# A change to a kernel

A Trainium2 kernel in raw Bass. Each change is traced through the code before it is run; then its result is given, and at the end why.

## The inputs

The reference program's inputs, by name, type and shape:

~~~text
x: float32 [4, 256, 128]
ctx_1024: float32 [4, 1601, 128]
mask_Bx1xSxS2_if1: int32 [4, 1, 256, 1601]
L0_xattn_Wqkv: float32 [384, 128]
L0_xattn_Wout: float32 [128, 128]
L0_xattn_b_out: float32 [128]
L0_xattn_Wgate: float32 [128, 128]
L0_xattn_b_gate: float32 [128]
L0_xattn_gamma: float32 [128]
L0_xattn_beta: float32 [128]
L0_ffn_weight: float32 [128, 128]
L0_ffn_aux_weight1: float32 [128, 128]
L0_ffn_aux_weight2: float32 [128, 128]
L0_ffn_bias: float32 [128]
L1_xattn_wq: float32 [128, 128]
L1_xattn_bq: float32 [128]
L1_xattn_wk: float32 [128, 128]
L1_xattn_bk: float32 [128]
L1_xattn_wv: float32 [128, 128]
L1_xattn_bv: float32 [128]
L1_xattn_wo: float32 [128, 128]
L1_xattn_bo: float32 [128]
L1_ffn_gate_W: float32 [128, 8]
L1_ffn_gate_b: float32 [8]
L1_ffn_expert_W: float32 [8, 128, 128]
L1_ffn_expert_b: float32 [8, 128]
~~~

## The kernel

This version passes the check below. Parts that the changes do not touch are left out, as marked.

~~~python
from contextlib import ExitStack, contextmanager
import concourse.bass as bass
from concourse import mybir
import numpy as np
NB, SQ, SK, D = 4, 256, 1601, 128
H, HD = 16, 8
E = 8
NT = NB * SQ
# ... lines 9 to 14 stand in the diff
BASIS, WIN = 128, 12
TERMS = [(0, 0), (0, 1), (1, 0), (1, 1), (0, 2), (2, 0)]
# ... lines 17 to 39 left out
def stage(nc, G, carried=()):
# ... lines 41 to 48 left out
CHUNKS = [(0, 1), (1, 5), (5, 9), (9, KT)]
NC = len(CHUNKS)
CHUNK_KEYS = [(TS * t0, min(TS * t1, SK)) for t0, t1 in CHUNKS]
LOW, HIGH = 6, 7
EPS = 1e-5
KEY_STEPS = [1 + (t1 - t0 + 1) // 2 for t0, t1 in CHUNKS]
COLUMNS = ("b_out", "b_gate", "b_ffn", "bq", "bk", "bv", "bo")
class SideBanks:
# ... lines 57 to 59 left out
    def fill(self, bank, *what):
        self.fillings[bank] += 1
        self.number[(bank, *what)] = self.fillings[bank]
# ... lines 63 to 94 stand in the diff
    kst, qst, ident, ones_mean = G["k_side"], G["q_side"], G["ident"], G["ones_mean"]
    UB, NJ = KT * NG, 2 * NB
    with ExitStack() as ctx:
        def sb(name, shape, dt=F32):
            return ctx.enter_context(nc.sbuf_tensor(name, shape, dt))
# ... lines 100 to 114 left out
        x, xn, att = sb("x", [128, NT]), sb("xn", [128, NT]), sb("att", [128, NT])
        qp = sb("q_parts", [128, 3, NT], BF16)
        power = sb("power", [128, 16])
# ... lines 118 to 127 left out
        col = {n: late["columns"][:, i:i + 1] for i, n in enumerate(COLUMNS)}
# ... lines 129 to 135 left out
        xst, xmv = sb("x_stats", [128, XT, 6]), sb("x_mean_var", [128, XT, 2])
        rab = sb("x_rstd", [128, XT, 2])
# ... lines 138 to 144 stand in the diff
        v1s = sb("v1", [128, 2, 4, H, VC])
        with ExitStack() as tables:
            k_cos, k_sin = (tables.enter_context(nc.sbuf_tensor(n, [128, SK], F32)) for n in ("k_cos_sb", "k_sin_sb"))
# ... lines 148 to 153 left out
        ecmp, etie = sb("compare", [128, TT, E, E]), sb("ties", [128, TT, E, E])
        comb_t = sb("comb_t", [E, SQ])
# ... lines 156 to 165 stand in the diff
        k0_out, k1_out, v1_out = ([sem(f"{a}_out{s}") for s in range(2)] for a in ("k0", "k1", "v1"))
        (ones_set, power_set, stats_set, values_set, x_stats, x_aggr, x_var, x_pow, spread, qa_ps, qa_scaled, xq_ready, rot_a, rot_b,
         q_full, q_hi, q_rest, q_mid, q_lo, plus, w_scaled) = (sem(n) for n in (
            "ones_set", "power_set", "stats_set", "values_set", "x_stats", "x_aggr", "x_var", "x_pow", "x_spread", "qa_ps", "qa_scaled",
            "xq_ready", "q_cosd", "q_sind", "q_full", "q_hi", "q_rest", "q_mid", "q_lo", "residual_added", "w_scaled"))
        (bn_done, aggr_done, var_done, rs_ready, cn_ready, r_spread, k0_full, hi0, rest0, mid0, lo0, rest1, mid1, lo1) = (sem(n) for n in (
            "bn_done", "aggr_done", "var_done", "rs_ready", "cn_ready", "r_spread", "k0_full", "hi0", "rest0", "mid0", "lo0",
# ... lines 173 to 184 left out
        GATE_STEPS = 17
        block = ctx.enter_context(nc.Block())
        def chunk_before(b, n, back):
            return divmod(NC * b + n - back, NC)
        def rows_of(t):
            return LAST if t == KT - 1 else TS
# ... lines 191 to 197 stand in the diff
                n = side.fill(bank, *what)
                if n > 1:
                    pe.wait_ge(seen[bank], n - 1)
            def beta_products():
                pe.wait_ge(w0_in, 48)
# ... lines 203 to 205 left out
                pe.wait_ge(wvg_in, 16)
# ... lines 207 to 212 left out
            def spread_x(bank, at, tiles, which):
# ... lines 214 to 217 left out
            def spread_rstd(bank, n):
                for t in range(*CHUNKS[n]):
                    r = rows_of(t)
                    at = TS * (t - CHUNKS[n][0])
# ... lines 222 to 224 left out
            def first_queries():
                pe.wait_ge(x_in, 16)
# ... lines 227 to 230 left out
            def other_queries(k):
                pe.wait_ge(xq_ready, k + 1)
                if k == 0:
                    for i, bank in enumerate((LOW, HIGH)):
# ... lines 235 to 241 left out
            def centre_x(k):
                pe.wait_ge(xrest_in, 16)
                fill(LOW, "xn", k)
                pe.matmul(ps[:, LOW, :], centre[:], x[:, 512 * k:512 * k + 512], start=True, stop=True).then_inc(made[LOW], 1)
# ... lines 246 to 254 stand in the diff
                if k == 0:
                    pe.wait_ge(cn_ready, NC * b + n + 1)
                    fill(LOW, "k0", b, n)
                    pe.matmul(ps[:, LOW, 0:w], w0c[:, 2, :], cn[:, k_0:k_1], start=True, stop=True).then_inc(made[LOW], 1)
# ... lines 259 to 265 stand in the diff
                        last = pe.matmul(ps[0:r, bank, 2 * D * i:2 * D * i + 2 * D], ct[:, TS * t:TS * t + r],
                                         wvv.rearrange("p l d -> p (l d)"), start=True, stop=True)
                    last.then_inc(made[bank], 1)
            def sample(j, c):
                if c == 0:
                    if j:
                        pe.wait_ge(gaps_in[1], 32)
                    pe.wait_ge(q_in, QL * (j + 1))
                    if j < NB:
                        pe.wait_ge(k_in[0], QL * (j + 1))
                    else:
                        pe.wait_ge(k1_in, QL * (j - NB + 1))
                for bank in (LOW, HIGH):
                    fill(bank, "sample", j, c)
                for h in range(H8):
                    for half, bank in enumerate((LOW, HIGH)):
# ... lines 282 to 293 left out
            def scores(u):
# ... lines 295 to 297 left out
                at = slice(TS * t, TS * t + width)
                if u >= 2:
                    pe.wait_ge(probs_ready, u - 1)
                if u % UB == 0:
                    pe.wait_ge(shift_in, 32 * (j + 1))
# ... lines 303 to 341 left out
            def fold_weights(k):
                if k == 0:
                    pe.wait_ge(late_in, 16 * N_LATE)
                    pe.wait_ge(seen[LOW], side.of(LOW, "betas"))
                    fill(LOW, "fold")
                    pe.matmul(ps[:, LOW, 0:1], late["wout"][:], beta_cols[:, 4:5], start=True, stop=True)
                    pe.matmul(ps[:, LOW, 1:2], late["L1_wo"][:], col["bv"], start=True, stop=True)
                    pe.matmul(ps[:, LOW, 128:256], late["wout_t"][:], late["wgate"][:], start=True, stop=True)
                    pe.matmul(ps[:, LOW, 256:384], late["ffn_a1t"][:], late["ffn_a2"][:], start=True, stop=True)\
                      .then_inc(made[LOW], 1)
                else:
                    pe.wait_ge(folds, 1)
                    pe.wait_ge(seen[LOW], side.of(LOW, "fold"))
                    fill(HIGH, "fold")
                    pe.matmul(ps[:, HIGH, 0:1], late["wgate"][:], folded[:, 0:1], start=True, stop=True)
                    pe.matmul(ps[:, HIGH, 128:256], late["ffn_wt"][:], w_a12[:], start=True, stop=True).then_inc(made[HIGH], 1)
# ... lines 358 to 479 left out
            pe.wait_ge(rs_ready, 3)
# ... lines 481 to 487 left out
            pe.wait_ge(const_in, 48)
# ... lines 489 to 496 left out
            for u in range(0, NJ * UB, 2):
                j, pair = u // UB, u % UB // 2
                for w in (u + 2, u + 3):
                    if w < NJ * UB:
# ... lines 501 to 505 left out
            pick(NJ - 1)
# ... lines 507 to 510 left out
            pe.transpose(ps[0:1, LOW, 0:128], least[:], ident[:]).then_inc(made[LOW], 1)
            for k in range(4, 9):
# ... lines 513 to 527 stand in the diff
                for n in range(NC):
                    load_turned_chunk(b, n)
            def load_turned_chunk(b, n):
# ... lines 531 to 542 stand in the diff
                sp.wait_ge(lo0, c + 1)
                if n == 0 and b > 1:
                    sp.wait_ge(scores_ready, UB * (b - 1))
                for r, (_, part) in enumerate(TERMS):
                    sp.dma_start(kst[r::HD, b % 2, :, k_0:k_1], kp0[:, s, part, 0:k_1 - k_0]).then_inc(k_in[n], 16)
            def store_keys(b, n):
                c, s = NC * b + n, n % 2
                (t0, t1), (k_0, k_1) = CHUNKS[n], CHUNK_KEYS[n]
                sp.dma_start(G["k_dram"][0, b, :, :, k_0:k_1], kp0[:, s, :, 0:k_1 - k_0]).then_inc(k0_out[s], 16)
                bank, _ = last_values(n)
                sp.wait_ge(seen[bank], side.of(bank, "v", b, n))
                sp.dma_start(G["v_dram"][1, b, :, t0:t1], v1s[:, s, 0:t1 - t0]).then_inc(v1_out[s], 16)
                sp.wait_ge(lo1, c + 1)
                sp.dma_start(G["k_dram"][1, b, :, :, k_0:k_1], kp1[:, s, :, 0:k_1 - k_0]).then_inc(k1_out[s], 16)
                if n == NC - 1:
                    sp.dma_start(G["v_dram"][0, b], v[:, b % 2]).then_inc(v0_out, 16)
            def load_queries_of(j):
                if j < NB:
                    sp.wait_ge(q_lo, 1 if j == 0 else 2)
                else:
                    sp.wait_ge(q1_lo, j - NB + 1)
                if j > 1:
                    sp.wait_ge(scores_ready, UB * (j - 1))
                    sp.wait_ge(q_in, QL * j)
                for r, (part, _) in enumerate(TERMS):
                    sp.dma_start(qst[r::HD, j % 2, :, :], qp[:, part, columns(j % NB)]).then_inc(q_in, 16)
            def load_second(j):
                b = j - NB
                if b == 0:
                    for s in range(2):
                        for out in (k1_out, v1_out):
                            sp.wait_ge(out[s], 16 * NB * NC // 2)
                    sp.wait_ge(v0_out, 16 * NB)
                else:
                    sp.wait_ge(k1_in, QL * b)
                load_keys(sp, G, 1, b, j % 2, k1_in)
                sp.wait_ge(probs_used, UB * (j - 1))
                if b:
                    sp.wait_ge(v1_in, 16 * b)
                sp.dma_start(v[:, j % 2], G["v_dram"][1, b]).then_inc(v1_in, 16)
            def load_shift(j):
                sp.wait_ge(seen[LOW], side.of(LOW, "maxima", j))
                for half in range(2):
                    row = HALF * half + SHIFT_ROW
                    sp.dma_start(qst[row:row + 1, j % 2, :, :], shift[H8 * half:H8 * half + H8, :]).then_inc(shift_in, 16)
            def store_output(b):
                if b:
                    sp.wait_ge(out_sem, 16 * TT * b)
                for t in range(TT):
                    sp.wait_ge(seen[HIGH], side.of(HIGH, "expert", b, t))
                    at = b * SQ + 128 * t
                    sp.dma_start(G["out"][at:at + 128], y[:, b % 2, t, :]).then_inc(out_sem, 16)
            def load_tables(n):
# ... lines 596 to 610 stand in the diff
                load_turned_chunk(0, n)
# ... lines 612 to 615 left out
            for dst, src in ((G["bias_w"], "bias_k"), (G["bias_g"], "bias_q"), (G["pick"], "pick_in")):
                sp.dma_start(dst[:], G[src]).then_inc(const_in, 16)
# ... lines 618 to 653 stand in the diff
                    for n in range(NC):
                        place_keys(j + 1, n)
                        store_keys(j + 1, n)
                    if j + 2 < NB:
                        load_turned(j + 2)
                    load_shift(j + 1)
                    if j + 2 < NB:
                        store_rstd(j + 2)
                        load_rstd(j + 2)
                else:
                    load_second(j + 1)
                    if j == NB - 1:
                        for dst, src in ((ew, G["expert_w"]), (gw, G["gate_w"]), (gbias, G["gate_b"].broadcast_to((128, E))),
                                         (eb, G["expert_b"]), (lower, G["lower_index"])):
                            sp.dma_start(dst[:], src).then_inc(expert_in, 16)
                    if j > NB:
                        store_output(j - NB - 1)
                    load_shift(j + 1)
            store_output(NB - 2)
            store_output(NB - 1)
            sp.wait_ge(out_sem, 16 * TT * NB)
            for s in range(2):
                sp.wait_ge(k0_out[s], 16 * NB * NC // 2)
        @block.gpsimd
        def _(pool):
            def look_at_mask(i):
                if i:
                    pool.wait_ge(mask_seen, i)
                b, (c, k_0, k_1) = i // 4, MASK_PIECES[i % 4]
                pool.dma_start(mask_q[:, 0:k_1 - k_0], G["mask"][b, 128 * c:128 * c + 128, k_0:k_1]).then_inc(mask_in, 16)
            def norm_context(b, n):
                k_0, k_1 = CHUNK_KEYS[n]
# ... lines 686 to 695 stand in the diff
                                   power[:, 0:2 * (t1 - t0)], ALU.pow).then_inc(x_pow, 1)
            def parts(b, n):
                c, s = NC * b + n, n % 2
                w = CHUNK_KEYS[n][1] - CHUNK_KEYS[n][0]
                pool.wait_ge(seen[HIGH], side.of(HIGH, "k1", b, n))
                pool.tensor_tensor(k1[:, s, 0:w], k1[:, s, 0:w], kp1[:, s, 0, 0:w], ALU.subtract).then_inc(rest1, 1)
                pool.wait_ge(seen[LOW], side.of(LOW, "k0", b, n))
                pool.tensor_tensor(ka[:, s, 0:w], ka[:, s, 0:w], kb[:, 0:w], ALU.add).then_inc(k0_full, 1)
                pool.wait_ge(hi0, c + 1)
                pool.tensor_tensor(ka[:, s, 0:w], ka[:, s, 0:w], kp0[:, s, 0, 0:w], ALU.subtract).then_inc(rest0, 1)
                pool.wait_ge(mid1, c + 1)
                pool.tensor_tensor(kp1[:, s, 2, 0:w], k1[:, s, 0:w], kp1[:, s, 1, 0:w], ALU.subtract).then_inc(lo1, 1)
                pool.wait_ge(mid0, c + 1)
                pool.tensor_tensor(kp0[:, s, 2, 0:w], ka[:, s, 0:w], kp0[:, s, 1, 0:w], ALU.subtract).then_inc(lo0, 1)
            def var_bank(k):
                return HIGH if k < 2 * NB else LOW
            def post_power(k):
                pool.wait_ge(seen[var_bank(k)], side.of(var_bank(k), "var", k))
                pool.tensor_tensor(prs[:], prs[:], power[:, 0:TT], ALU.pow).then_inc(post_pow, 1)
# ... lines 715 to 719 left out
                pool.tensor_tensor(qp[:, 2, cols], ph[:], qp[:, 1, cols], ALU.subtract).then_inc(q1_lo, 1)
# ... lines 721 to 765 stand in the diff
        def _(act):
            def exp(u):
                rows = rows_of(u % UB // NG)
# ... lines 769 to 786 left out
            def second_keys(b, n):
                c, s = NC * b + n, n % 2
                w = CHUNK_KEYS[n][1] - CHUNK_KEYS[n][0]
                if c == 0:
                    act.wait_ge(cols_in, 16)
# ... lines 792 to 797 left out
            def middle_of_second(b, n):
# ... lines 799 to 818 left out
            for dst, src in ((w0, "w0"), (gb, "L0_gb"), (centre, "centre")):
                act.dma_start(dst[:], G[src]).then_inc(w0_in, 16)
            act.dma_start(ident[:], G["ident_in"]).then_inc(ident_in, 16)
            act.dma_start(wvg[:], G["wvg"]).then_inc(wvg_in, 16)
            for dst, src in ((q_cos, "q_cos"), (q_sin, "q_sin")):
                act.dma_start(dst[:], G[src]).then_inc(q_tab_in, 16)
            for dst, src in ((wk1[:], "L1_wk"), (w0c[:, 4, :], "L1_wv")):
                act.dma_start(dst, G[src]).then_inc(wk1_in, 16)
            act.dma_start(late["columns"][:], G["columns"]).then_inc(cols_in, 16)
# ... lines 828 to 830 left out
            second_keys(0, 0)
# ... lines 832 to 835 left out
            middle_of_second(0, 0)
            second_keys(0, 1)
            high_of_first(1)
            middle_of_second(0, 1)
            middle_of_first(1)
# ... lines 841 to 847 stand in the diff
                if (j, i - 5) == QUERIES_AT[1]:
                    high_queries(1)
                if (j, i - 9) == QUERIES_AT[1]:
# ... lines 851 to 857 stand in the diff
        def _(dve):
            def half(n):
                return slice(512 * n, 512 * n + 512)
            def x_deviations(t0, t1):
                dve.wait_ge(xtok_in if t0 == 0 else xtok_rest_in, 16)
                for t in range(t0, t1):
                    dve.bn_stats(xst[:, t, :], xtok[:, t, :]).then_inc(x_stats, 1)
                dve.wait_ge(x_stats, t1)
                for t in range(t0, t1):
                    dve.bn_aggr(xmv[:, t, :], xst[:, t, :]).then_inc(x_aggr, 1)
                dve.wait_ge(x_aggr, t1)
                dve.tensor_scalar(rab[:, t0:t1, 0], xmv[:, t0:t1, 1], EPS, None, ALU.add).then_inc(x_var, 1)
                dve.tensor_scalar(rab[:, t0:t1, 1], xmv[:, t0:t1, 1], 1.0 + EPS, EPS * EPS, ALU.mult, ALU.add).then_inc(x_var, 1)
            def turn_first_queries():
                dve.wait_ge(spread, 1)
                dve.wait_ge(qa_ps, 1)
                dve.wait_ge(q_tab_in, 32)
# ... lines 875 to 888 left out
            def norm_queries(k):
                cols, bank = (slice(SQ, SQ + 512), 4) if k == 0 else (slice(SQ + 512, NT), 5)
                dve.wait_ge(spread, k + 2)
                dve.wait_ge(xrest_in, 16)
# ... lines 893 to 917 left out
            def norm_x(k):
                cols = slice(512 * k, 512 * k + 512)
                dve.wait_ge(made[HIGH], side.of(HIGH, "xn", k))
                dve.tensor_copy(xn[:, cols], ps[:, HIGH, :]).then_inc(seen[HIGH], 1)
# ... lines 922 to 942 stand in the diff
                if n < 2:
# ... lines 944 to 946 left out
                else:
# ... lines 948 to 950 left out
                    dve.wait_ge(seen[bank], side.of(bank, "r", n))
# ... lines 952 to 960 stand in the diff
                w = k_1 - k_0
# ... lines 962 to 972 left out
                for to in range(0, 128, 32):
                    at = to ^ 32
                    last = dve.scalar_tensor_tensor(out=kb[to:to + 32, 0:w], in0=ps[at:at + 32, LOW, 0:w], scalar=beta_cols[at:at + 32, 2:3],
# ... lines 976 to 985 left out
            def middle_part(b, n):
                c, s = NC * b + n, n % 2
# ... lines 988 to 990 left out
            def both_values(b, n, k):
                c, s = NC * b + n, n % 2
                t0, t1 = CHUNKS[n]
                if k == 0:
# ... lines 995 to 999 left out
                        dve.wait_ge(values_set, 3)
# ... lines 1001 to 1007 stand in the diff
                    pieces = ((a0, a1),)
                dve.wait_ge(made[bank], side.of(bank, "v", b, n))
                for p0, p1 in pieces:
                    r, nt = rows_of(p1 - 1), p1 - p0
                    at = 2 * D * (p0 - a0)
                    both = ps[0:r, bank, at:at + 2 * D * nt].rearrange("p (t l h d) -> p t l h d", l=2, h=H, d=HD)
                    dve.tensor_tensor(v[0:r, b % 2, p0:p1, :, 0:HD], both[:, :, 0],
                                      rs[0:r, b % 2, p0:p1].unsqueeze(2).unsqueeze(3).broadcast_to((r, nt, H, HD)), ALU.mult)
                    last = dve.tensor_copy(v1s[0:r, s, p0 - t0:p1 - t0, :, 0:HD], both[:, :, 1])
                last.then_inc(seen[bank], 1)
            def keys(b, n):
                rotate_keys(b, n)
                both_values(b, n, 0)
                high_part(b, n)
                if KEY_STEPS[n] > 2:
                    both_values(b, n, 1)
                middle_part(b, n)
            def look_at_mask(i):
                _, k_0, k_1 = MASK_PIECES[i % 4]
                dve.wait_ge(mask_in, 16 * (i + 1))
                at = 2 * NB + i
                dve.tensor_reduce(checks[:, at:at + 1], mask_q[:, 0:k_1 - k_0], AX.X, ALU.min, apply_absolute_value=True)\
                   .then_inc(mask_seen, 1)
# ... lines 1031 to 1035 left out
            def make_shift(j):
                dve.wait_ge(made[LOW], side.of(LOW, "maxima", j))
                if j:
                    dve.wait_ge(shift_in, 32 * j)
# ... lines 1040 to 1050 left out
            def finish(j):
                dve.wait_ge(seen[HIGH], side.of(HIGH, "pick", j))
                dve.tensor_scalar(inside[:], den[:], MOST, None, ALU.is_lt).then_inc(den_below, 1)
                dve.wait_ge(den_below, j + 1)
                dve.scalar_tensor_tensor(out=inside[:], in0=den[:], scalar=LEAST, in1=inside[:],
                                         op0=ALU.is_gt, op1=ALU.mult).then_inc(den_inside, 1)
                dve.wait_ge(den_inside, j + 1)
                dve.reciprocal(den[:], den[:]).then_inc(den_ready, 1)
                dve.wait_ge(den_ready, j + 1)
                dst = att[:, columns(j % NB)]
                dve.tensor_tensor(dst, num[:], den[:], ALU.mult).then_inc(batch_done, 1)
                dve.wait_ge(batch_done, j + 1)
                dve.scalar_tensor_tensor(out=inside[:], in0=dst, scalar=0.0, in1=inside[:],
                                         op0=ALU.mult, op1=ALU.is_lt).then_inc(all_inside, 1)
                dve.wait_ge(all_inside, j + 1)
                dve.tensor_reduce(checks[:, j:j + 1], inside[:], AX.X, ALU.min).then_inc(checked, 1)
            def fold_weights(k):
                if k == 0:
                    dve.wait_ge(made[LOW], side.of(LOW, "fold"))
                    dve.tensor_tensor(folded[:, 0:1], ps[:, LOW, 0:1], col["b_out"], ALU.add)
                    dve.tensor_tensor(folded[:, 1:2], ps[:, LOW, 1:2], col["bo"], ALU.add)
                    dve.tensor_copy(w_og[:], ps[:, LOW, 128:256]).then_inc(folds, 1)
                    dve.tensor_copy(w_a12[:], ps[:, LOW, 256:384]).then_inc(seen[LOW], 1)
                else:
                    dve.wait_ge(made[HIGH], side.of(HIGH, "fold"))
                    dve.tensor_tensor(half_bz[:], ps[:, HIGH, 0:1], col["b_gate"], ALU.add).then_inc(bz_summed, 1)
                    dve.wait_ge(bz_summed, 1)
                    dve.tensor_scalar(half_bz[:], half_bz[:], 0.5, None, ALU.mult).then_inc(folds, 1)
                    dve.tensor_copy(w_123[:], ps[:, HIGH, 128:256]).then_inc(seen[HIGH], 1)
# ... lines 1080 to 1133 left out
            def choose(b):
                def bc(a, shape):
                    return a.broadcast_to(shape)
                first = GATE_STEPS * b
# ... lines 1138 to 1174 left out
                dve.wait_ge(gate_step, first + 16)
# ... lines 1176 to 1178 left out
            def weigh(b):
                out = y[:, b % 2]
                if b > 1:
                    dve.wait_ge(out_sem, 16 * TT * (b - 1))
                dve.wait_ge(made[LOW], side.of(LOW, "base", b))
                dve.tensor_copy(out, ps[:, LOW, 0:SQ].rearrange("p (t d) -> p t d", d=D)).then_inc(seen[LOW], 1)
                dve.wait_ge(seen[LOW], side.of(LOW, "base", b))
# ... lines 1186 to 1198 left out
            def decide():
                dve.wait_ge(checked, NJ)
# ... lines 1201 to 1206 left out
            def copy_betas():
                dve.wait_ge(made[LOW], side.of(LOW, "betas"))
                dve.tensor_copy(beta_cols[:, 0:3], ps[:, LOW, 0:3])
# ... lines 1210 to 1229 stand in the diff
            rotate_keys(0, 0)
            rest_of_queries(0)
# ... lines 1232 to 1239 stand in the diff
            x_deviations(2, XT)
            for c in range(2):
# ... lines 1242 to 1244 left out
                norm_context(n)
# ... lines 1246 to 1295 stand in the diff
            for j in range(NB - 1, NJ):
                take_sums(j - 1)
# ... lines 1298 to 1323 stand in the diff
            project(NB - 1)
# ... lines 1325 to 1332 left out
def load_keys(eng, G, layer, b, slot, done, terms=range(len(TERMS))):
    kd = G["k_dram"][layer, b].rearrange("(i h) s k -> i s h k", h=H8)
    for n in terms:
        eng.dma_start(G["k_side"][n::HD, slot, :, 0:SK], kd[:, TERMS[n][1]]).then_inc(done, 16)
def layer_norm_x(nc, G, tag, src, dst):
    ps, ones_mean = G["ps"], G["ones_mean"]
    HALF, PER = NT // 2, NT // 256
    with ExitStack() as ctx:
        sq = ctx.enter_context(nc.sbuf_tensor(f"ln_sq_{tag}", [128, NT], F32))
        rstd = ctx.enter_context(nc.sbuf_tensor(f"ln_rstd_{tag}", [128, 2 * PER], F32))
# ... lines 1343 to 1413 left out
    ps = G["ps"]
# ... lines 1415 to 1450 left out
def attention_full_maximum(nc, G, layer, att):
    ps = G["ps"]
    bias = layer == 0
    with ExitStack() as ctx:
        def sb(name, shape, dt=F32):
            return ctx.enter_context(nc.sbuf_tensor(f"{name}_redo{layer}", shape, dt))
# ... lines 1457 to 1474 left out
        if not bias:
# ... lines 1476 to 1485 left out
            mask_in, mask_ready, any_ready, none_ready, neg_ready, neg_done, any_turned, any_bc, num_ready, den_fixed, num_fixed = (
                sem(n) for n in ("mask_in", "mask_ready", "any_ready", "none_ready", "neg_ready", "neg_done",
                                 "any_turned", "any_bc", "num_ready", "den_fixed", "num_fixed"))
# ... lines 1489 to 1743 left out
def gate_output(nc, G, x, xn, att):
    ps = G["ps"]
    with ExitStack() as ctx:
# ... lines 1747 to 1750 left out
        v_full, o_ps, o_ready, z_ps, hb_ready, tanh_ready, diff, gated, plus = (
# ... lines 1752 to 1793 left out
    ps = G["ps"]
# ... lines 1795 to 1826 left out
    ps = G["ps"]
# ... lines 1828 to 1845 left out
def experts(nc, G, x, xn, ew):
    ps = G["ps"]
    TT = NT // 128
    with ExitStack() as ctx:
        def sb(name, shape, dt=F32):
            return ctx.enter_context(nc.sbuf_tensor(f"{name}_again", shape, dt))
# ... lines 1852 to 1865 left out
        gs_ps, ct_ps, ct_sb, yp, base_summed, base_ready, weighted, biased, done, out_sem = (sem(n) for n in (
# ... lines 1867 to 1979 left out
def all_again(nc, G):
    with ExitStack() as ctx:
        def sb(name, shape, dt=F32):
            return ctx.enter_context(nc.sbuf_tensor(f"{name}_again", shape, dt))
        x, xn, att = sb("x", [128, NT]), sb("xn", [128, NT]), sb("att", [128, NT])
# ... lines 1985 to 2010 left out
def program(nc, G):
    with ExitStack() as ctx:
        def sb(name, shape, dt=F32):
            return ctx.enter_context(nc.sbuf_tensor(name, shape, dt))
        G["ps"] = ctx.enter_context(nc.psum_tensor("ps", [128, 8, 512], F32))
# ... lines 2016 to 2022 left out
        G["ident"], G["pick"] = sb("ident", [128, 128]), sb("pick", [128, 2, HG * HD])
# ... lines 2024 to 2032 left out
def shape_constants():
# ... lines 2034 to 2037 left out
    def parts(a):
        hi, rest = bf16(a.astype(np.float32))
        mid, rest = bf16(rest)
        return hi, mid, bf16(rest)[0]
    def resize(n):
        at = (np.arange(n) + 0.5) * BASIS / n - 0.5
# ... lines 2044 to 2047 left out
    base = np.exp(-dist * 0.1) - dist * 0.05
# ... lines 2049 to 2087 left out
    side, group = side_order(), group_order()
# ... lines 2089 to 2108 left out
def kernel(**inputs):
# ... lines 2110 to 2114 left out
    G = {k: nc.dram_tensor(f"in_{k}", a.shape, mybir.dt.from_np(a.dtype), kind="ExternalInput").ap()
         for k, a in arrays.items()}
    for k in ("bias_q", "bias_k", "ones_row", "zero_row"):
        G[k] = G[k].bitcast(BF16)
# ... lines 2119 to 2122 left out
    G["r_dram"] = nc.dram_tensor("r_scratch", (NB, SKP), F32).ap()
# ... lines 2124 to 2126 left out
~~~

## The check

Each version is built for the chip and then run in the instruction-level simulator with its race detector on. The run must end, and the outputs must be finite and agree with the reference within bounds. A version can fail by a data race, a semaphore race, a deadlock, NaN or inf, wrong values, a read of memory that it has not written, or a refusal by the build. The simulator fills memory that was never written with NaN and refuses most reads of bytes that still belong to an earlier tile.

## Change 1, to the kernel above

~~~diff
--- before.py
+++ after.py
@@ -9,6 +9,7 @@
 TS = 124
 KT = (SK + TS - 1) // TS
 LAST = SK - TS * (KT - 1)
+ROWS = SK // KT
 SKP = TS * KT
 HG = 4
 NG = H // HG
@@ -63,32 +64,38 @@
         return self.fillings[bank]
     def of(self, bank, *what):
         return self.number[(bank, *what)]
+KEY_OFFSETS = (0, 3, 5)
 def keys_at(j, slot):
     if j == 0:
-        first = {0: (0, 2), 6: (0, 3), 23: (1, 0), 26: (1, 1), 33: (1, 2), 40: (1, 3)}
+        first = {0: (0, 2), 6: (0, 3), 23: (1, 0), 27: (1, 1), 40: (1, 2), 46: (1, 3)}
     elif j < NB - 1:
-        first = {at: (j + 1, n) for n, at in enumerate((6, 9, 16, 23))}
+        first = {at: (j + 1, n) for n, at in enumerate((7, 11, 18, 25))}
     else:
         return None
     for at, (b, n) in first.items():
-        if slot - at in (0, 2, 3)[:KEY_STEPS[n]]:
-            return b, n, (0, 2, 3).index(slot - at)
+        if slot - at in KEY_OFFSETS[:KEY_STEPS[n]]:
+            return b, n, KEY_OFFSETS.index(slot - at)
     return None
 def sample_at(j):
-    return (45, 47, 49) if j == 0 else (30, 32, 34) if j < NB - 1 else (26, 29, 32)
-QUERIES_AT = ((0, 11), (0, 13))
-TURN_RSTD_AT = {(0, 15): 1, (0, 50): 2, (1, 35): 3}
+    return (35, 37, 39) if j == 0 else (33, 35, 37) if j < NB - 1 else (34, 37, 40)
+QUERIES_AT = ((0, 13), (0, 15))
+TURN_RSTD_AT = {(0, 21): 1, (1, 6): 2, (2, 6): 3}
 CENTRE_X_AT = ((0, 17), (0, 19))
-FOLD_AT = ((0, 51), (1, 5))
+FOLD_AT = ((1, 4), (1, 5))
 PICK_AT = 3
+LOOKS = {1: (0, 1), 2: (0, 1), NB - 1: (1, 3), NB: (1, 3), NB + 1: (1, 2), NB + 2: (1, 2)}
+def looks_of(j):
+    first = sum(sum(LOOKS[i]) for i in LOOKS if i < j)
+    ahead, after = LOOKS.get(j, (0, 0))
+    return range(first, first + ahead), range(first + ahead, first + ahead + after)
 def gate_at(j, slot):
     if not 1 <= j <= NB:
         return None
-    base = 36 if j < NB - 1 else 8
+    base = 38 if j < NB - 1 else 8
     steps = (0, 2, 3, 5, 6, 8, 9, 11, 12)
     return steps.index(slot - base) if slot - base in steps else None
 def expert_at(j, slot):
-    steps = (8, 10, 11, 13, 14, 19, 20, 22, 25)
+    steps = (8, 10, 11, 13, 14, 24, 25, 27, 30)
     return steps.index(slot) if j > NB and slot in steps else None
 def main_path(nc, G):
     ps, checks = G["ps"], G["checks"]
@@ -138,7 +145,7 @@
         q_cos, q_sin = sb("q_cos_sb", [128, SQ]), sb("q_sin_sb", [128, SQ])
         tok, ct, cn = sb("ctx_tokens", [128, KT, D]), sb("ctx_turned", [128, SK]), sb("ctx_normed", [128, SK])
         stats, mv = sb("row_stats", [128, KT, 6]), sb("mean_var", [128, KT, 2])
-        rs, rs_t = sb("rstd", [128, 2, KT]), sb("rstd_turned", [KT, TS])
+        rs, rs_t, rs_row = sb("rstd", [128, 2, KT]), sb("rstd_turned", [KT, TS]), sb("rstd_rows", [128, KT])
         KW = max(k1 - k0 for k0, k1 in CHUNK_KEYS)
         ka, kb, k1 = sb("k0", [128, 2, KW]), sb("k0_swapped", [128, KW]), sb("k1", [128, 2, KW])
         kp0, kp1 = sb("k0_parts", [128, 2, 3, KW], BF16), sb("k1_parts", [128, 2, 3, KW], BF16)
@@ -156,10 +163,10 @@
         y = sb("y", [128, 2, TT, D])
         side = SideBanks()
         made, seen = ({bank: sem(f"side{bank}_{what}") for bank in (LOW, HIGH)} for what in ("filled", "read"))
-        (x_in, xrest_in, xtok_in, xtok_rest_in, w0_in, wvg_in, ident_in, wk1_in, cols_in, q_tab_in, const_in, late_in, expert_in, r_out, r_in,
+        (x_in, xrest_in, xtok_in, xtok_rest_in, w0_in, wvg_in, ident_in, wk1_in, cols_in, q_tab_in, const_in, late_in, expert_in, r_out, r_in, rt_in, tok_all_in,
          v0_out, q0_out, q_in, k1_in, v1_in, shift_in, mask_in, out_sem) = (sem(n) for n in (
             "x_in", "x_rest_in", "x_tok_in", "x_tok_rest_in", "w0_in", "wvg_in", "ident_in", "wk1_in", "cols_in", "q_tab_in", "const_in", "late_in",
-            "expert_in", "r_out", "r_in", "v0_out", "q0_out", "q_in", "k1_in", "v1_in", "shift_in", "mask_in", "out_sem"))
+            "expert_in", "r_out", "r_in", "rt_in", "tok_all_in", "v0_out", "q0_out", "q_in", "k1_in", "v1_in", "shift_in", "mask_in", "out_sem"))
         tok_in, ct_in = ([sem(f"{a}_in{n}") for n in range(NC)] for a in ("tok", "ct"))
         table_in, gaps_in = ([sem(f"{a}_in{n}") for n in range(2)] for a in ("table", "gaps"))
         k_in = [sem(f"k_in{n}") for n in range(NC)]
@@ -191,7 +198,7 @@
         def columns(b):
             return slice(b * SQ, (b + 1) * SQ)
         def last_values(n):
-            return (LOW, HIGH)[KEY_STEPS[n] - 2], n
+            return (HIGH, LOW)[KEY_STEPS[n] - 2], n
         @block.tensor
         def _(pe):
             def fill(bank, *what):
@@ -246,9 +253,9 @@
                 fill(HIGH, "xn", k)
                 spread_x(HIGH, 0, range(NB * k, NB * k + NB), 0).then_inc(made[HIGH], 1)
             def turn_rstd(b):
-                pe.wait_ge(rs_ready, b + 3)
+                pe.wait_ge(rt_in, 16 * b)
                 fill(HIGH, "rstd", b)
-                pe.transpose(ps[0:KT, HIGH, 0:TS], rs[0:TS, b % 2, :], ident[0:TS, 0:TS]).then_inc(made[HIGH], 1)
+                pe.transpose(ps[0:TS, HIGH, 0:KT], rs_t[:], ident[0:KT, 0:KT]).then_inc(made[HIGH], 1)
             def keys(b, n, k):
                 (t0, t1), (k_0, k_1) = CHUNKS[n], CHUNK_KEYS[n]
                 w = k_1 - k_0
@@ -259,7 +266,7 @@
                     fill(HIGH, "k1", b, n)
                     pe.matmul(ps[:, HIGH, 0:w], wk1[:], ct[:, k_0:k_1], start=True, stop=True).then_inc(made[HIGH], 1)
                 else:
-                    bank, tiles = (LOW, HIGH)[k - 1], range(t0 + 2 * (k - 1), min(t0 + 2 * k, t1))
+                    bank, tiles = (HIGH, LOW)[k - 1], range(t0 + 2 * (k - 1), min(t0 + 2 * k, t1))
                     fill(bank, "v", b, n)
                     for i, t in enumerate(tiles):
                         r = rows_of(t)
@@ -513,15 +520,17 @@
                 experts(NB - 1, k)
         @block.sync
         def _(sp):
-            def load_tokens(b, n):
+            def load_tokens(n):
                 t0, t1 = CHUNKS[n]
-                if b:
-                    sp.wait_ge(bn_done, KT * (b - 1) + t1)
                 full = min(t1, KT - 1)
-                sp.dma_start(tok[0:TS, t0:full, :], G["ctx"][b, TS * t0:TS * full].rearrange("(t p) d -> p t d", p=TS))\
+                sp.dma_start(tok[0:TS, t0:full, :], G["ctx"][0, TS * t0:TS * full].rearrange("(t p) d -> p t d", p=TS))\
                   .then_inc(tok_in[n], 16)
                 if t1 == KT:
-                    sp.dma_start(tok[0:LAST, KT - 1, :], G["ctx"][b, SK - LAST:SK]).then_inc(tok_in[n], 16)
+                    sp.dma_start(tok[0:LAST, KT - 1, :], G["ctx"][0, SK - LAST:SK]).then_inc(tok_in[n], 16)
+            def load_token_rows(b):
+                sp.wait_ge(bn_done, KT * b)
+                sp.dma_start(tok[0:ROWS, :, :], G["ctx"][b, 0:KT * ROWS].rearrange("(p t) d -> p t d", t=KT)).then_inc(tok_all_in, 16)
+                sp.dma_start(tok[ROWS:ROWS + 1, 0:SK - KT * ROWS, :], G["ctx"][b:b + 1, KT * ROWS:SK]).then_inc(tok_all_in, 16)
             def load_turned(b):
                 bank, n = last_values(NC - 1)
                 sp.wait_ge(made[bank], side.of(bank, "v", b - 1, n))
@@ -531,12 +540,15 @@
                 k_0, k_1 = CHUNK_KEYS[n]
                 sp.dma_start(ct[:, k_0:k_1], G["ctx_t"][b, :, k_0:k_1]).then_inc(ct_in[n], 16)
             def store_rstd(b):
-                sp.wait_ge(seen[HIGH], side.of(HIGH, "rstd", b))
-                sp.dma_start(G["r_dram"][b].rearrange("(t p) -> t p", p=TS), rs_t[:]).then_inc(r_out, 16)
+                sp.wait_ge(rs_ready, b + 3)
+                sp.dma_start(G["r_dram"][b].rearrange("(p t) -> p t", t=KT), rs_row[0:TS, :]).then_inc(r_out, 16)
             def load_rstd(b):
                 sp.wait_ge(r_out, 16 * b)
                 sp.wait_ge(made[LOW], side.of(LOW, "k0", b - 1, NC - 1))
                 sp.dma_start(cn[:], G["r_dram"][b:b + 1, 0:SK].broadcast_to((128, SK))).then_inc(r_in, 16)
+                if b > 1:
+                    sp.wait_ge(made[HIGH], side.of(HIGH, "rstd", b - 1))
+                sp.dma_start(rs_t[:], G["r_dram"][b].rearrange("(t p) -> t p", p=TS)).then_inc(rt_in, 16)
             def place_keys(b, n):
                 c, s = NC * b + n, n % 2
                 k_0, k_1 = CHUNK_KEYS[n]
@@ -596,15 +608,15 @@
                 k_0, k_1 = ((0, CHUNK_KEYS[1][1]), (CHUNK_KEYS[1][1], SK))[n]
                 for dst, src in ((k_cos, "k_cos"), (k_sin, "k_sin")):
                     sp.dma_start(dst[:, k_0:k_1], G[src][:, k_0:k_1]).then_inc(table_in[n], 16)
-            load_tokens(0, 0)
+            load_tokens(0)
             sp.dma_start(xtok[:, 0:2, :], G["x_tok"][:, 0:2, :]).then_inc(xtok_in, 16)
-            load_tokens(0, 1)
+            load_tokens(1)
             sp.dma_start(x[:, 0:SQ], G["x_t"][:, 0:SQ]).then_inc(x_in, 16)
             load_turned_chunk(0, 0)
             load_turned_chunk(0, 1)
             load_tables(0)
-            load_tokens(0, 2)
-            load_tokens(0, 3)
+            load_tokens(2)
+            load_tokens(3)
             sp.dma_start(xtok[:, 2:XT, :], G["x_tok"][:, 2:XT, :]).then_inc(xtok_rest_in, 16)
             sp.dma_start(x[:, SQ:NT], G["x_t"][:, SQ:NT]).then_inc(xrest_in, 16)
             for n in (2, 3):
@@ -618,36 +630,38 @@
             place_keys(0, 0)
             load_queries_of(0)
             place_keys(0, 1)
-            for n in range(NC):
-                load_tokens(1, n)
             sp.wait_ge(gaps_in[0], 64)
             load_shift(0)
+            load_token_rows(1)
             store_keys(0, 0)
             store_keys(0, 1)
+            place_keys(0, 2)
+            store_rstd(1)
+            place_keys(0, 3)
+            load_turned(1)
+            load_rstd(1)
             for r in (HD - 2, HD - 1):
                 sp.dma_start(kst[r::HD, 1].rearrange("p h k -> p (h k)"), G["ones_row"].broadcast_to((H, H8 * SKP))).then_inc(gaps_in[1], 16)
-            for n in (2, 3):
-                place_keys(0, n)
-                store_keys(0, n)
+            load_token_rows(2)
+            store_keys(0, 2)
+            store_keys(0, 3)
+            load_queries_of(1)
+            place_keys(1, 0)
             for n in late:
                 if n != "columns":
                     sp.dma_start(late[n][:], G[n]).then_inc(late_in, 16)
-            load_turned(1)
-            store_rstd(1)
-            load_rstd(1)
-            for n in range(NC):
-                load_tokens(2, n)
-            load_queries_of(1)
+            store_keys(1, 0)
+            place_keys(1, 1)
+            load_shift(1)
+            store_keys(1, 1)
             sp.dma_start(G["q_dram"][0], qp[:]).then_inc(q0_out, 16)
-            for n in range(NC):
+            for n in (2, 3):
                 place_keys(1, n)
                 store_keys(1, n)
             load_turned(2)
-            load_shift(1)
             store_rstd(2)
             load_rstd(2)
-            for n in range(NC):
-                load_tokens(3, n)
+            load_token_rows(3)
             for j in range(1, NJ - 1):
                 load_queries_of(j + 1)
                 if j + 1 < NB:
@@ -686,10 +700,12 @@
                 pool.wait_ge(ct_in[n], 16 * (b + 1))
                 pool.wait_ge(r_in, 16 * b)
                 pool.tensor_tensor(cn[:, k_0:k_1], cn[:, k_0:k_1], ct[:, k_0:k_1], ALU.mult).then_inc(cn_ready, 1)
-            def power_of(b, t0=0, t1=KT):
-                n = 1 if t0 == 0 else 2 if t1 < KT else 3
-                pool.wait_ge(var_done, n if b == 0 else b + 3)
-                pool.tensor_tensor(rs[0:TS, b % 2, t0:t1], rs[0:TS, b % 2, t0:t1], power[0:TS, t0:t1], ALU.pow).then_inc(rs_ready, 1)
+            def power_of(t0, t1):
+                pool.wait_ge(var_done, 1 if t0 == 0 else 2 if t1 < KT else 3)
+                pool.tensor_tensor(rs[0:TS, 0, t0:t1], rs[0:TS, 0, t0:t1], power[0:TS, t0:t1], ALU.pow).then_inc(rs_ready, 1)
+            def power_of_rows(b):
+                pool.wait_ge(var_done, b + 3)
+                pool.tensor_tensor(rs_row[0:TS, :], rs_row[0:TS, :], power[0:TS, 0:KT], ALU.pow).then_inc(rs_ready, 1)
             def x_power(n, t0, t1):
                 pool.wait_ge(x_var, 2 * n + 2)
                 pool.tensor_tensor(rab[:, t0:t1, :].rearrange("p t a -> p (t a)"), rab[:, t0:t1, :].rearrange("p t a -> p (t a)"),
@@ -721,45 +737,47 @@
             pool.memset(power[:], -0.5).then_inc(power_set, 1)
             pool.memset(v[:, 0].rearrange("p t h c -> p (t h c)"), 1.0).then_inc(values_set, 1)
             pool.wait_ge(power_set, 1)
-            power_of(0, *CHUNKS[0])
+            power_of(*CHUNKS[0])
             x_power(0, 0, 2)
-            power_of(0, *CHUNKS[1])
+            power_of(*CHUNKS[1])
             pool.memset(v1s[:].rearrange("p s t h c -> p (s t h c)"), 1.0).then_inc(values_set, 1)
             parts(0, 0)
             pool.memset(zeros[:], 0.0).then_inc(zeroed, 1)
             parts(0, 1)
-            power_of(0, CHUNKS[2][0], KT)
+            power_of(CHUNKS[2][0], KT)
             x_power(1, 2, XT)
             pool.memset(v[:, 1].rearrange("p t h c -> p (t h c)"), 1.0).then_inc(values_set, 1)
-            for n in (2, 3):
-                parts(0, n)
-            power_of(1)
-            pool.wait_ge(seen[LOW], side.of(LOW, "xn", 1))
-            pool.tensor_tensor(x[:], x[:], xn[:], ALU.add).then_inc(plus, 1)
+            parts(0, 2)
+            power_of_rows(1)
+            parts(0, 3)
             for b in range(1, NB):
                 for n in range(NC):
                     norm_context(b, n)
+                if b == 1:
+                    pool.wait_ge(seen[LOW], side.of(LOW, "xn", 1))
+                    pool.tensor_tensor(x[:], x[:], xn[:], ALU.add).then_inc(plus, 1)
+                if b == 2:
+                    look_at_mask(0)
                 for n in range(NC):
                     parts(b, n)
                     if b + 1 < NB and n == 2:
-                        power_of(b + 1)
+                        power_of_rows(b + 1)
                 if b > 1:
+                    look_at_mask(b - 1)
                     for k in range(2):
                         post_power(2 * (b - 2) + k)
                     query_parts(b - 2)
             for j in range(NB - 1, NJ - 1):
-                first = 4 * (j - NB + 1)
-                look_at_mask(first)
-                look_at_mask(first + 1)
                 if j <= NB:
                     for k in range(2):
                         post_power(2 * (j - 1) + k)
-                    look_at_mask(first + 2)
                     query_parts(j - 1)
                 else:
                     post_power(2 * NB + j - NB - 1)
-                    look_at_mask(first + 2)
-                look_at_mask(first + 3)
+                for looks in looks_of(j):
+                    for i in looks:
+                        if i + 1 < 4 * NB:
+                            look_at_mask(i + 1)
             post_power(3 * NB - 2)
             post_power(3 * NB - 1)
         @block.scalar
@@ -841,7 +859,7 @@
             for u in range(NJ * UB):
                 exp(u)
                 j, i = u // UB, u % UB
-                for lag, part in ((3, second_keys), (7, middle_of_second)):
+                for lag, part in ((2, second_keys), (6, middle_of_second)):
                     key = keys_at(j, i - lag)
                     if key is not None and key[2] == 0:
                         part(*key[:2])
@@ -851,7 +869,7 @@
                     middle_queries(1)
                 if gate_at(j, i - 3) in (0, 4):
                     gate(j - 1, gate_at(j, i - 3))
-                if expert_at(j, i - 3) == 4:
+                if expert_at(j, i - 7) == 4:
                     gate_exps(j - 5)
             gate_exps(NB - 1)
         @block.vector
@@ -922,21 +940,32 @@
                 dve.wait_ge(seen[HIGH], side.of(HIGH, "xn", k))
                 dve.wait_ge(made[LOW], side.of(LOW, "xn", k))
                 dve.tensor_tensor(xn[:, cols], xn[:, cols], ps[:, LOW, :], ALU.mult).then_inc(seen[LOW], 1)
-            def token_stats(b, n):
+            def token_stats(n):
                 t0, t1 = CHUNKS[n]
-                dve.wait_ge(tok_in[n], (32 if t1 == KT else 16) * (b + 1))
+                dve.wait_ge(tok_in[n], 32 if t1 == KT else 16)
                 for t in range(t0, t1):
                     r = rows_of(t)
                     dve.bn_stats(stats[0:r, t, :], tok[0:r, t, :]).then_inc(bn_done, 1)
-            def token_variances(b, n):
-                t0, t1 = CHUNKS[n]
-                dve.wait_ge(bn_done, KT * b + t1)
+                dve.wait_ge(bn_done, t1)
                 for t in range(t0, t1):
                     r = rows_of(t)
                     dve.bn_aggr(mv[0:r, t, :], stats[0:r, t, :]).then_inc(aggr_done, 1)
-            def deviations(b, t0=0, t1=KT):
-                dve.wait_ge(aggr_done, KT * b + t1)
-                dve.tensor_scalar(rs[0:TS, b % 2, t0:t1], mv[0:TS, t0:t1, 1], EPS, None, ALU.add).then_inc(var_done, 1)
+            def deviations(t0, t1):
+                dve.wait_ge(aggr_done, t1)
+                dve.tensor_scalar(rs[0:TS, 0, t0:t1], mv[0:TS, t0:t1, 1], EPS, None, ALU.add).then_inc(var_done, 1)
+            def row_deviations(b):
+                dve.wait_ge(tok_all_in, 32 * b)
+                for t in range(KT):
+                    r = ROWS + (t < SK - KT * ROWS)
+                    dve.bn_stats(stats[0:r, t, :], tok[0:r, t, :]).then_inc(bn_done, 1)
+                dve.wait_ge(bn_done, KT * (b + 1))
+                for t in range(KT):
+                    r = ROWS + (t < SK - KT * ROWS)
+                    dve.bn_aggr(mv[0:r, t, :], stats[0:r, t, :]).then_inc(aggr_done, 1)
+                dve.wait_ge(aggr_done, KT * (b + 1))
+                if b > 1:
+                    dve.wait_ge(r_out, 16 * (b - 1))
+                dve.tensor_scalar(rs_row[0:TS, :], mv[0:TS, :, 1], EPS, None, ALU.add).then_inc(var_done, 1)
             def norm_context(n):
                 k_0, k_1 = CHUNK_KEYS[n]
                 dve.wait_ge(ct_in[n], 16)
@@ -952,9 +981,8 @@
                     dve.sem_inc(cn_ready, 1)
             def copy_turned_rstd(b):
                 dve.wait_ge(made[HIGH], side.of(HIGH, "rstd", b))
-                if b > 1:
-                    dve.wait_ge(r_out, 16 * (b - 1))
-                dve.tensor_copy(rs_t[:], ps[0:KT, HIGH, 0:TS]).then_inc(seen[HIGH], 1)
+                dve.tensor_copy(rs[0:TS, b % 2, :], ps[0:TS, HIGH, 0:KT]).then_inc(seen[HIGH], 1)
+                dve.wait_ge(seen[HIGH], side.of(HIGH, "rstd", b))
             def rotate_keys(b, n):
                 c, s = NC * b + n, n % 2
                 k_0, k_1 = CHUNK_KEYS[n]
@@ -1001,7 +1029,7 @@
                     if n == 0 and b > 1:
                         dve.wait_ge(probs_used, UB * (b - 1))
                         dve.wait_ge(v0_out, 16 * (b - 1))
-                bank, a0, a1 = (LOW, HIGH)[k], t0 + 2 * k, min(t0 + 2 * k + 2, t1)
+                bank, a0, a1 = (HIGH, LOW)[k], t0 + 2 * k, min(t0 + 2 * k + 2, t1)
                 if a1 == KT and a1 - a0 > 1:
                     pieces = ((a0, a1 - 1), (a1 - 1, a1))
                 else:
@@ -1210,20 +1238,14 @@
                 dve.tensor_copy(beta_cols[:, 4:5], ps[:, LOW, 4:5]).then_inc(seen[LOW], 1)
                 flat = w0[:].rearrange("p i d -> p (i d)")
                 dve.tensor_scalar(flat, flat, gb[:, 0:1], None, ALU.mult).then_inc(w_scaled, 1)
-            def next_stats(b, chunks):
-                if b < NB:
-                    for n in chunks:
-                        token_stats(b, n)
-                    for n in chunks:
-                        token_variances(b, n)
             dve.memset(ones_mean[:], 1.0 / D).then_inc(ones_set, 1)
             dve.memset(mv[:].rearrange("p t s -> p (t s)"), 1.0).then_inc(stats_set, 1)
             dve.wait_ge(stats_set, 1)
-            next_stats(0, (0,))
-            deviations(0, *CHUNKS[0])
+            token_stats(0)
+            deviations(*CHUNKS[0])
             x_deviations(0, 2)
-            next_stats(0, (1,))
-            deviations(0, *CHUNKS[1])
+            token_stats(1)
+            deviations(*CHUNKS[1])
             copy_betas()
             norm_context(0)
             turn_first_queries()
@@ -1232,8 +1254,9 @@
             both_values(0, 0, 0)
             norm_context(1)
             low_queries(0)
-            next_stats(0, (2, 3))
-            deviations(0, CHUNKS[2][0], KT)
+            token_stats(2)
+            token_stats(3)
+            deviations(CHUNKS[2][0], KT)
             rotate_keys(0, 1)
             for k in range(2):
                 both_values(0, 1, k)
@@ -1246,50 +1269,44 @@
             for k in range(2):
                 norm_queries(k)
             keys(0, 2)
-            next_stats(1, (0, 1))
+            row_deviations(1)
             keys(0, 3)
-            next_stats(1, (2, 3))
-            deviations(1)
             for k in range(2):
                 turn_queries(k)
-            copy_turned_rstd(1)
             rest_of_queries(1)
             for k in range(2):
                 norm_x(k)
             low_queries(1)
+            copy_turned_rstd(1)
             keys(1, 0)
             keys(1, 1)
-            next_stats(2, (0, 1))
-            keys(1, 2)
-            next_stats(2, (2, 3))
-            deviations(2)
-            keys(1, 3)
             for c in range(2):
                 sample_maxima(1, c)
             make_shift(1)
-            copy_turned_rstd(2)
-            fold_weights(0)
+            row_deviations(2)
+            keys(1, 2)
+            keys(1, 3)
             copy_sums(0)
             for j in range(1, NB - 1):
                 take_sums(j - 1)
                 if j == 1:
-                    fold_weights(1)
-                else:
+                    for k in range(2):
+                        fold_weights(k)
+                copy_turned_rstd(j + 1)
+                finish(j - 1)
+                if j > 1:
                     query_parts(j - 2)
                 keys(j + 1, 0)
-                finish(j - 1)
                 keys(j + 1, 1)
-                next_stats(j + 2, (0, 1))
+                if j + 2 < NB:
+                    row_deviations(j + 2)
                 keys(j + 1, 2)
-                next_stats(j + 2, (2, 3))
-                if j + 2 < NB:
-                    deviations(j + 2)
                 keys(j + 1, 3)
                 for c in range(2):
                     sample_maxima(j + 1, c)
                 make_shift(j + 1)
-                if j == 1:
-                    copy_turned_rstd(3)
+                for i in looks_of(j)[1]:
+                    look_at_mask(i)
                 gate(j - 1)
                 second_queries(j - 1)
                 copy_sums(j)
@@ -1298,26 +1315,23 @@
                 if j == NB - 1:
                     query_parts(j - 2)
                 finish(j - 1)
-                first = 4 * (j - NB + 1)
-                if j < NJ - 1:
-                    look_at_mask(first)
                 if j <= NB:
                     gate(j - 1)
-                    look_at_mask(first + 1)
                     second_queries(j - 1)
                     query_parts(j - 1)
                 else:
                     project(j - NB - 1)
-                    if j < NJ - 1:
-                        look_at_mask(first + 1)
                     choose(j - NB - 1)
                     weigh(j - NB - 1)
                 if j < NJ - 1:
-                    look_at_mask(first + 2)
+                    ahead, after = looks_of(j)
+                    for i in ahead:
+                        look_at_mask(i)
                     for c in range(2):
                         sample_maxima(j + 1, c)
                     make_shift(j + 1)
-                    look_at_mask(first + 3)
+                    for i in after:
+                        look_at_mask(i)
                 copy_sums(j)
             take_sums(NJ - 1)
             finish(NJ - 1)
~~~

### Trace

1. Diff hunks in order.
- Constants: `ROWS`, `KEY_OFFSETS = (0, 3, 5)`, and new slots in `keys_at`, `sample_at`, `QUERIES_AT`, `TURN_RSTD_AT`, `FOLD_AT`, `LOOKS`, gate and expert steps.
- Buffers and semaphores: new `rs_row` [128, KT], new `rt_in` and `tok_all_in`.
- PE: `last_values` swaps banks, `turn_rstd` transposes `rs_t` into `ps[0:TS, HIGH, 0:KT]`, and `keys` steps 1 and 2 use HIGH, LOW.
- SP: `load_token_rows`, `store_rstd` from `rs_row`, a second DMA in `load_rstd`, and a reordered main list.
- Pool: `power_of_rows`, moved `plus` and mask looks.
- ACT: lags 3, 7 become 2, 6; expert lag 3 becomes 7.
- DVE: `row_deviations`, `copy_turned_rstd` into `rs`, swapped banks in `both_values`, reordered body.

2. Sizes. KT = 1724 // 124 = 13, LAST = 1601 - 1488 = 113, ROWS = 1601 // 13 = 123, NG = 16 // 4 = 4, UB = 13 * 4 = 52, so a sample's slots are 0..51. KEY_STEPS = [2, 3, 3, 3].

3. Does the row layout lose tokens? `G["ctx"][b, 0:KT * ROWS]` covers 1599 tokens, token 13p + t. Tokens 1599 and 1600 go to partition 123, t = 0, 1. `r = ROWS + (t < SK - KT * ROWS)` is 124 for t = 0, 1 and 123 afterwards, so no unwritten token is read. `rs_row[0:TS, :]` also covers `mv[123, 2:13]`: `dve.memset(mv...)` set 1.0 and batch 0 left finite values there. The store "(p t)" writes 124 * 13 = 1612 = SKP values; the read back "(t p)" has shape [13, 124]. The transpose with `ident[0:KT, 0:KT]` gives [124, 13]. Closed.

4. Can the new semaphores be met early? `tok_all_in` takes two DMAs per batch and is awaited at 32b; the next pair waits `bn_done` at 13(b + 1), which follows the DVE wait. `rt_in` is awaited at 16b, and load b > 1 waits `made[HIGH]` for rstd b - 1, reached after PE's wait. `rs_row` is rewritten only after `r_out` reaches 16(b - 1). `rs_ready` is 3 + b at batch b, matching `b + 3`. Closed.

5. Do the swapped banks agree? PE step 1 fills HIGH after k1, step 2 fills LOW after k0. DVE uses `(HIGH, LOW)[k]`, and `last_values` gives HIGH for chunk 0 and LOW for the others. `load_turned` then waits for the last value matmul, on LOW; matmuls complete in program order according to the Trainium skill's page on TensorE. The prelude's PE fills are left out, so their order against `norm_context(1)` cannot be checked.

6. PE slots for j = 0 by hand.
- (0,2): 0, 3, 5. (0,3): 6, 9, 11. Queries 13, 15. Centring 17, 19. rstd(1) 21.
- (1,0): 23, 26. (1,1): 27, 30, 32. Samples 35, 37, 39. (1,2): 40, 43, 45. (1,3): 46, 49, 51.
Every PE step lies at or below 51. The DVE body has the same order: `keys(0, 2)`, `keys(0, 3)`, queries, `norm_x`, `copy_turned_rstd(1)`, `keys(1, 0)`, `keys(1, 1)`, samples, `keys(1, 2)`, `keys(1, 3)`. No mismatch on the DVE side.

7. Do the ACT slots still fit? The loop is `for u in range(NJ * UB)`, `j, i = u // UB, u % UB`, `for lag, part in ((2, second_keys), (6, middle_of_second))`, `key = keys_at(j, i - lag)`, called when `key[2] == 0`.
- First: (0,2) at 0: second_keys at i = 2, middle at i = 6.
- Middle: (1,0) at 23: 25 and 29. (1,2) at 40: 42 and 46.
- Last: (1,3) at 46: second_keys at i = 48, middle at i = 52. The largest i is 51.
Could j = 1 pick it up? At j = 1, i = 0, the call is `keys_at(1, -6)`; its table is {7, 11, 18, 25}, and -6 - 7 = -13 is no offset. `keys_at` is not carried over the boundary. The old code had (1,3) at 40 and lag 7, so i = 47, in range. For j = 1 the last start 25 gives i = 31, in range. Thus `middle_of_second(1, 3)` is never emitted.

8. Who waits for it? Pool's `parts(b, n)` has `pool.wait_ge(mid1, c + 1)` before the instructions that raise `lo1` and `lo0`. The body of `middle_of_second` is left out, but it is the ACT step between `rest1` and `mid1`: `parts` subtracts `kp1[:, s, 1, 0:w]` after the wait, and the printed DVE `middle_part` serves the first layer with `mid0`. For (1,3), c = 7, the wait wants 8. Calls made are c = 0..6, so `mid1` stands at 7.

9. Can a later call supply the eighth count? The next middle is (2,0) at j = 1, i = 13. PE must first pass slot (1, 6), `turn_rstd(2)`, with `pe.wait_ge(rt_in, 32)`. SP raises `rt_in` in `load_rstd(2)`, which stands after `place_keys(1, 3)`, with `sp.wait_ge(lo0, c + 1)` = 8. `lo0` gets its eighth count in pool's `parts(1, 3)`, after the `mid1` wait. PE waits on SP, SP on pool, pool on ACT, and ACT needs scores and the k1 fill of (2,0) at slot 7, beyond PE's block. The cycle has no outside increment.

10. Remaining places, briefly. SP before this point: `load_token_rows(2)` wants `bn_done` 26, supplied by `row_deviations(1)`; `load_shift(1)` wants the maxima from slot 39, whose needs `q_in` and `k_in[0]` are issued earlier. The late DMAs precede `place_keys(1, 1)`, so `FOLD_AT` (1, 4) is served. These close.

11. Weighing. The dropped ACT call is fixed by constants when the code is traced, so it holds on every schedule. The prelude bank order is only unseen. The forecast is that all engines stall early in sample 1, with pool at `mid1` >= 8, SP at `lo0` >= 8 and PE at `rt_in` >= 32: a deadlock before any output is stored.

Verdict before the run: it deadlocks (chance of passing: 4 in 100).

### Result

The version deadlocked.

~~~text
DeadlockException: Deadlock detected!
simulate(): machine quiescent with 10 timeline(s) still parked — deadlock:
  Core 0: ACT waits for PE, PE waits for SP, SP waits for PL, PL waits for ACT.
  The program has branches, so an instruction said to be still to come may never run.
  Core 0: ACT is stuck at I-6664 (Activation, kernel.py:814): side7_filled (Sem101) is 27 and must be >= 29. PE I-1058 (Matmult, kernel.py:258) would add 1, but comes 1 instruction after I-1057, where PE is stuck; 76 more instructions would add to it.
  Core 0: PE is stuck at I-1057 (EventSemaphore, just before kernel.py:258): rt_in (Sem119) is 16 and must be >= 32. SP I-5846 (DMACopy, kernel.py:551) would add 16, but comes 17 instructions after I-5823, where SP is stuck; 1 more instruction would add to it.
  Core 0: SP is stuck at I-5823 (DMACopy, kernel.py:559): lo0 (Sem182) is 7 and must be >= 8. PL I-6219 (TensorTensor, kernel.py:725) would add 1, but comes 1 instruction after I-6217, where PL is stuck; 8 more instructions would add to it.
  Core 0: PL is stuck at I-6217 (TensorTensor, kernel.py:723): mid1 (Sem184) is 7 and must be >= 8. ACT I-6684 (Activation, kernel.py:820) would add 1, but comes 13 
~~~

## Trying a fix

Steps 7 to 9 found this: the pool line's `mid1` of 7 against 8 is the call for (1, 3), lost at i = 52. SP's `lo0` and PE's `rt_in` of 16 follow. A repair must emit it by i = 51; lag 5 leaves the PE slots alone.

~~~diff
--- before.py
+++ after.py
@@ -860,5 +860,5 @@
                 exp(u)
                 j, i = u // UB, u % UB
-                for lag, part in ((2, second_keys), (6, middle_of_second)):
+                for lag, part in ((2, second_keys), (5, middle_of_second)):
                     key = keys_at(j, i - lag)
                     if key is not None and key[2] == 0:
~~~

With lag 5, (1, 3) at slot 46 gives i = 51, so the eighth `mid1` can be raised inside sample 0; all other starts stay in range. The calls for (1, 0) and (2, 0) now precede the next `second_keys`, but the pool's `rest1` for a chunk needs no later chunk. The risk is a later fault that the early stall hid, since only sample 0 and the start of sample 1 have run. Chance of passing: 77 in 100.

The patched version passed the check.

The run confirms that lag 5 cures the fault: the eighth call is made at i = 51. The patched version was not run on a chip. "A repair must emit it by i = 51" is too strict: a lookup carried into sample 1, ahead of `second_keys(2, 0)` at i = 9, would serve too. The order of (3, 0) also changes. With lag 5 the lookup for `middle_of_second` still drops a start above 46.

## Why change 1 failed

A wait needs an increment that can be reached. The rule comes from the code: a lookup with j fixed by `u // UB` finds a call only where start plus lag is below UB = 52. Before the change (1, 3) stood at 40 with lag 7, so i = 47 was in range. The Trainium skill's page on debugging hangs names unsatisfiable waits as a usual cause. The ring of waits stands in the instructions themselves and not in their timing, so a chip would hang too.

The trace in hindsight. The forecast was right. Step 7 decided it, and steps 8 and 9 closed the ring; these three hold. The message shows the same four engines in the same order. Step 8 rested on left-out bodies: it took `middle_of_second` as the step that raises `mid1` once per call and `middle_part` as serving `mid0`. The failing run and the pass of the patched version support the first. Step 5 left the prelude's PE fills open; the failing run got past them, into sample 1, and the patched version ran to the end.

To carry over. When slots or lags in a per-sample schedule table are changed, add each lag to the last start slot and check that the sum stays below the loop's period, or that the lookup carries over into the next sample.
